# A change to a kernel

A Trainium2 kernel in raw Bass. Each change is traced through the code before it is run; then its result is given, and at the end why.

## The inputs

From the reference program:

~~~python
kernel_name = 'mk_adj_ffn_d2_adj_r2_f5fae4'
~~~

The reference program's inputs, by name, type and shape:

~~~text
x: float32 [1354, 256]
adj: float32 [1354, 1354]
L0_gnn_W: float32 [256]
L0_ffn_ln1_g: float32 [256]
L0_ffn_ln1_b: float32 [256]
L0_ffn_ln2_g: float32 [256]
L0_ffn_ln2_b: float32 [256]
L0_ffn_wq: float32 [256, 256]
L0_ffn_bq: float32 [256]
L0_ffn_wk: float32 [256, 256]
L0_ffn_bk: float32 [256]
L0_ffn_wv: float32 [256, 256]
L0_ffn_bv: float32 [256]
L0_ffn_wo: float32 [256, 256]
L0_ffn_bo: float32 [256]
L0_ffn_router_w: float32 [256, 8]
L0_ffn_router_b: float32 [8]
L0_ffn_w1: float32 [8, 256, 1024]
L0_ffn_b1: float32 [8, 1024]
L0_ffn_w2: float32 [8, 1024, 256]
L0_ffn_b2: float32 [8, 256]
L1_gnn_W: float32 [256, 256]
L1_gnn_attn_l: float32 [256, 1]
L1_gnn_attn_r: float32 [256, 1]
L1_ffn_Wg: float32 [256, 8]
L1_ffn_bg: float32 [8]
L1_ffn_W1: float32 [8, 256, 1024]
L1_ffn_b1: float32 [8, 1024]
L1_ffn_W2: float32 [8, 1024, 256]
L1_ffn_b2: float32 [8, 256]
~~~

## The kernel

This version passes the check below. Parts that the changes do not touch are left out, as marked.

~~~python
from contextlib import ExitStack
import numpy as np
import concourse.bass as bass
from concourse import mybir
F32 = mybir.dt.float32
F32R = mybir.dt.float32r
BF16 = mybir.dt.bfloat16
I32 = mybir.dt.int32
ALU = mybir.AluOpType
ACT = mybir.ActivationFunctionType
AX_X = mybir.AxisListType.X
P = 128
N = 1354
D = 256
DT = D // P
T = -(-N // P)
NP = T * P
LAST = N - (T - 1) * P
H = 8
DK = D // H
QC = 452
QB = 4
THIRDS = 3
COVER = THIRDS * QC
PARTS = (4, 4, 3)
NC4 = NP // QB
KB = 3
KC = 452
E = 8
F = 1024
FT = F // P
CAP = int(np.ceil(N * 1.6 / E))
CAPP = CAP + CAP % 2
CT = -(-CAPP // P)
CREM = CAPP - (CT - 1) * P
# ... lines 36 to 38 left out
WCOLS = DT * F + FT * D + FT + DT
# ... lines 40 to 42 left out
FAR = 1.0e6
UNDER = -87.3365
EPS = 1e-5
SCALE = float(1.0 / np.sqrt(np.float32(DK)))
GA = 8
GB = T - GA
X_PARTS = ((0, 4), (4, 8), (8, T))
C_ID = 0
C_TRI = C_ID + P
C_VALID = C_TRI + P
C_LT = C_VALID + T
C_OFF = C_LT + E * E
C_LE = C_OFF + E
C_K = C_LE + E * E
C_TILE = C_K + T
C_END = C_TILE + TILES1 + 1
V_G1, V_B1, V_G2, V_B2, V_BQ, V_BK = (2 * i for i in range(6))
V_RB, V_GB = 12, 13
V_END = 14
# ... lines 62 to 74 left out
def build_program(nc, a, out):
    with ExitStack() as ctx:
# ... lines 77 to 80 left out
        def place(name, shape, dtype=F32, parts=P):
            offsets[name] = cursor[0]
            size = int(np.prod(shape)) * (2 if dtype == BF16 else 4)
            t = nc.alloc_sbuf_tensor_at(name, [parts] + list(shape), dtype, offset=cursor[0])
            cursor[0] += -(-size // 32) * 32
            assert cursor[0] <= top, (name, cursor[0], top)
            return t
# ... lines 88 to 135 left out
        tile_expert = place("tile_expert", [TILES1 + 1], I32)
        zeros = place("zeros", [D])
        arena = cursor[0]
        assert arena + E * W1COLS * 4 <= top, (arena, top)
        w_l1 = place("w_l1", [E, W1COLS])
        half_l1 = arena + 4 * W1COLS * 4
        cursor[0] = arena
        adj0 = [place(f"adj0_{i}", [NP]) for i in range(3)]
        cursor[0] = arena
        w_l0 = [place(f"w_l0_{i}", [WCOLS]) for i in range(2)]
        attn_at = cursor[0]
        v_all = place("v_all", [T, D])
        v_st = [place(f"v_st{i}", [T, 2 * DK]) for i in range(2)]
        q_st = [place(f"q_st{i}", [NP], F32R) for i in range(3)]
        k_st = [place(f"k_st{i}", [NP], F32R) for i in range(3)]
        expo = [place(f"expo{i}", [QC]) for i in range(8)]
        ctx_raw = [place(f"ctx_raw{i}", [QC]) for i in range(2)]
        den_even = place("den_even", [DT, COVER])
        den_odd = place("den_odd", [DT, COVER])
        mx4 = place("mx4", [T, KB])
        negm = place("negm", [T])
        m_hl = place("m_hl", [2 * T], F32R)
        m_rows = place("m_rows", [P], F32R, 2 * T)
        cursor[0] = offsets["expo0"]
        proj = [place(f"proj{i}", [NC4]) for i in range(2)]
        proj_hi = [place(f"proj_hi{i}", [NC4], F32R) for i in range(2)]
        proj_lo = [place(f"proj_lo{i}", [NC4], F32R) for i in range(2)]
        assert cursor[0] <= offsets["ctx_raw0"]
        cursor[0] = attn_at
        xs0 = [place(f"xs0_{i}", [CT, D]) for i in range(2)]
        w_hi = [place(f"w_hi{i}", [B1AT], F32R) for i in range(2)]
        w_lo = [place(f"w_lo{i}", [B1AT], F32R) for i in range(2)]
        b_l0 = [place(f"b_l0_{i}", [FT + DT]) for i in range(2)]
        xs_t_all = place("xs_t_all", [DT, CAPP])
        xs_hi = place("xs_hi", [DT, CAPP], F32R)
        xs_lo = place("xs_lo", [DT, CAPP], F32R)
        h0 = [place(f"h0_{i}", [CAPP]) for i in range(2)]
        h_lo = place("h_lo", [FT, CAPP], F32R)
        y0_t = place("y0_t", [DT, CAPP])
# ... lines 175 to 198 left out
        ident = const[:, C_ID:C_ID + P]
# ... lines 200 to 215 left out
        ps = ctx.enter_context(nc.psum_tensor("ps", [P, 8, 512], F32))
        def normed_dve(k, t=T - 1):
            return (k - 1) * ((T + 1) // 2) + t // 2 + 1
        def normed_act(k, t=T - 1):
            return (k - 1) * (T // 2) + (t + 1) // 2
        def scratch(name, shape):
            return nc.dram_tensor(name, shape, F32, kind="Internal").ap()
# ... lines 223 to 225 left out
        def sem(name):
            return ctx.enter_context(nc.semaphore(name))
# ... lines 228 to 258 left out
        s_s1 = sem("max_slot_filled")
        s_mx = sem("max_slot_emptied")
# ... lines 261 to 264 left out
        s_exp = sem("exp_ready")
        s_av = sem("attn_product_done")
        s_cr = sem("ctx_third_copied")
# ... lines 268 to 270 left out
        s_ctx = sem("ctx_normed")
# ... lines 272 to 285 left out
        s_w0 = [sem(f"w_l0_loaded{i}") for i in range(2)]
# ... lines 287 to 353 left out
        W2 = slice(DT * F, B1AT)
        hg_flat = u_or_h[:, 0:T * D]
        UNITS = THIRDS * T
        CHUNKS = T * KB
        WTS = 16 * 7
        PRIMED = 1
        primed = [s_exp, s_av, s_cr, *s_cout, s_h0, s_hlo, s_y0_ps, s_yt, s_yo_ps, s_yo, *s_ys,
                  s_g1, s_y1_ps, s_y1, s_y1o]
        block = ctx.enter_context(nc.Block())
        GROUPS = [range(third * T + sum(PARTS[:n]), third * T + sum(PARTS[:n + 1]))
                  for third in range(H * THIRDS) for n in range(len(PARTS))]
        TURN = [(h + 1) * CHUNKS + h + min(2, (H - 1 - h) * CHUNKS) for h in range(H)]
        SLOTS = H * CHUNKS + H
        def chunk_of(slot):
            return divmod(slot - sum(at < slot for at in TURN), CHUNKS)
        FILL = TURN[0] + 7
        AHEAD = 8
        def slots_by(phase):
            return min(SLOTS, FILL + -(-SLOTS * (phase + 1) // len(GROUPS)) + min(phase + 1, AHEAD))
        YT_AT = 3
        @block.sync
        def _(sp):
            for n, (lo, hi) in enumerate(X_PARTS):
                sp.dma_start(x_res[:, lo:hi, :], a["x"][lo * P:hi * P, :].rearrange("(t p) d -> p t d", p=P)).then_inc(s_x[n], 16)
            sp.dma_start(const[:, :], a["const"]).then_inc(s_const, 16)
            sp.dma_start(rows[:, :, :].rearrange("p a d -> p (a d)"),
                         a["rows"].partition_broadcast(P)).then_inc(s_const, 16)
            adj = a["adj_t"].rearrange("(t p) n -> t p n", p=P)
            for j in range(3):
                sp.dma_start(adj0[j][:, :], adj[j]).then_inc(s_adj0[j], 16)
            for name, dst in (("vecs", vecs[:, :]), ("w_attn", w_attn[:, :, :, :]), ("w_graph", w_graph[:, :, 0:D]),
                              ("w_graph_t", w_graph_t[:, :, :]), ("attn_lr", attn_lr[:, :, :]),
                              ("w_router", w_router[:, :, :, :]), ("b2_l1", b2_l1[:, :])):
                sp.dma_start(dst, a[name]).then_inc(s_wts, 16)
            def load_row(slots, loaded, readers, j, k):
                sp.wait_ge(readers, j - 2)
                sp.dma_start(slots[k][:, :], adj[j]).then_inc(loaded[k], 16)
            with sp.Fori(0, (T - 3) // 3) as i:
                for k in range(3):
                    load_row(adj0, s_adj0, s_g0_row, i * 3 + (3 + k), k)
            for j in range(3 + (T - 3) // 3 * 3, T):
                load_row(adj0, s_adj0, s_g0_row, j, j % 3)
            sp.wait_ge(s_zero, 1)
            sp.dma_start(xs0_d.rearrange("(k p) d -> p k d", p=P),
                         zeros[:, None, :].to_broadcast([P, SLOTS0 // P, D])).then_inc(s_zfill, 16)
            sp.dma_start(xs1_d.rearrange("(k p) d -> p k d", p=P),
                         zeros[:, None, :].to_broadcast([P, TILES1, D])).then_inc(s_zfill, 16)
            sp.wait_ge(s_g0_row, T)
            for e in range(2):
                sp.dma_start(w_l0[e][:, :], a["w_l0"][e]).then_inc(s_w0[e], 16)
            for n, (hi_d, lo_d, mt, c) in enumerate(qk_chunks):
                there = (slice(mt * P, mt * P + P), slice(c * NC4, c * NC4 + NC4))
                sp.wait_ge(s_qk_hi, n + 1)
                sp.dma_start(hi_d[there], proj_hi[n % 2].bitcast(F32)[:, :]).then_inc(s_qk_out[n % 2], 16)
                sp.wait_ge(s_qk_lo, n + 1)
                sp.dma_start(lo_d[there], proj_lo[n % 2].bitcast(F32)[:, :]).then_inc(s_qk_out[n % 2], 16)
            for k in range(2):
                sp.wait_ge(s_qk_out[k], 16 * len(qk_chunks))
            def load_stack(h):
                k, rows_at = h % 3, slice(h * DK, (h + 1) * DK)
                for b, src in enumerate((q_hi_d, q_hi_d, q_lo_d)):
                    sp.dma_start(q_st[k].bitcast(F32)[b * DK:(b + 1) * DK, :], src[rows_at, :]).then_inc(s_stack[k], 16)
                for b, src in enumerate((k_hi_d, k_lo_d, k_hi_d)):
                    sp.dma_start(k_st[k].bitcast(F32)[b * DK:(b + 1) * DK, :], src[rows_at, :]).then_inc(s_stack[k], 16)
            def load_values(k, h):
                sp.dma_start(v_st[k][:, :, 0:DK], v_all[:, :, h * DK:(h + 1) * DK]).then_inc(s_v_st[k], 16)
            def load_max(h):
                sp.wait_ge(s_mx, TURN[h] + 1)
                sp.dma_start(q_st[h % 3].bitcast(F32)[3 * DK:3 * DK + 2, :].rearrange("c (t p) -> c t p", p=P),
                             m_rows.bitcast(F32)[:, :]).then_inc(s_mload[h % 3], 16)
            load_stack(0)
            load_stack(1)
# ... lines 426 to 429 left out
            load_max(0)
            def store_third(h, third):
                rows_at = slice((h % 4) * DK, (h % 4 + 1) * DK)
                cols = slice(third * QC, (third + 1) * QC)
                n = h * THIRDS + third
                if n == 0:
                    sp.wait_ge(s_pad, 1)
                sp.wait_ge(s_cr, PRIMED + n + 1)
                for b, dst in enumerate((ctx_even, den_even, ctx_odd, den_odd)):
                    sp.dma_start(dst[rows_at, h // 4, cols],
                                 ctx_raw[n % 2][b * DK:(b + 1) * DK, :]).then_inc(s_cout[n % 2], 16)
            for h in range(H):
                if h >= 1:
                    if h + 2 < H:
                        sp.wait_ge(s_s2, h * UNITS)
                        load_stack(h + 2)
                    store_third(h - 1, 2)
                    if h + 1 < H:
                        load_values((h + 1) % 2, h + 1)
                store_third(h, 0)
                store_third(h, 1)
                if h + 1 < H:
                    load_max(h + 1)
            store_third(H - 1, 2)
            def load_xs0(k, e):
                sp.dma_start(xs0[k][:, 0:CT - 1, :], xs0_d[bass.ds(e * CAPP, (CT - 1) * P), :]
                             .rearrange("(c p) d -> p c d", p=P)).then_inc(s_xs0[k], 16)
                sp.dma_start(xs0[k][0:CREM, CT - 1, :],
                             xs0_d[bass.ds(e * CAPP + (CT - 1) * P, CREM), :]).then_inc(s_xs0[k], 16)
            sp.wait_ge(s_scat, 16 * T)
            load_xs0(0, 0)
            load_xs0(1, 1)
            def experts(i, last):
                for k in range(2):
                    e = i * 2 + k
                    if not last:
                        sp.wait_ge(s_w1lo, e + 1)
                        sp.wait_ge(s_w2lo, e + 1)
                        sp.dma_start(w_l0[k][:, :], a["w_l0"][bass.ds(e + 2, 1), :, :]
                                     .rearrange("a p n -> p (a n)")).then_inc(s_w0[k], 16)
                        sp.wait_ge(s_xt_ps, e + 1)
                        load_xs0(k, e + 2)
# ... lines 472 to 498 left out
            def store_y1(t):
                sp.wait_ge(s_y1, PRIMED + t + 1)
                sp.dma_start(ys1_d[bass.ds(t * P, P), :], y1t[:, :]).then_inc(s_y1o, 16)
# ... lines 502 to 515 left out
        def _(pool):
            for s in primed:
                pool.sem_inc(s, PRIMED)
            pool.memset(zeros[:, :], 0.0).then_inc(s_zero, 1)
            pool.memset(ones[:, :], 1.0).then_inc(s_ones, 1)
            pool.memset(v_all[:, T - 1, :], 0.0).then_inc(s_vz, 1)
            for k in range(2):
                pool.memset(v_st[k][:, 0:T - 1, DK:2 * DK], 1.0).then_inc(s_vz, 1)
                pool.memset(v_st[k][:, T - 1, DK:2 * DK], 0.0).then_inc(s_vz, 1)
            pool.wait_ge(s_vz, 5)
            for k in range(2):
                pool.memset(v_st[k][0:LAST, T - 1, DK:2 * DK], 1.0).then_inc(s_vz, 1)
            for k in range(3):
                pool.memset(k_st[k].bitcast(F32)[3 * DK:3 * DK + 2, :], 1.0).then_inc(s_kone, 1)
            pool.wait_ge(s_vz, 7)
            pool.wait_ge(s_kone, 3)
            pool.wait_ge(s_v_ps, T)
            pool.memset(ctx_even[:, :, COVER:NP], 0.0).then_inc(s_pad, 1)
            pool.wait_ge(s_zfill, 32)
            pool.wait_ge(s_norm_dve, normed_dve(3))
            pool.wait_ge(s_norm_act, normed_act(3))
            pool.wait_ge(s_idx, 1)
            for t in range(T):
                pool.indirect_dma_start(
                    out=xs0_d[:, :], out_offset=bass.IndirectOffsetOnAxis(ap=idx[:, 0, t:t + 1], axis=0),
                    in_=nat[:, t, :], in_offset=None, bounds_check=SLOTS0 - 1, oob_is_err=False).then_inc(s_scat, 16)
            pool.wait_ge(s_u2, T)
            pool.tensor_tensor(x_res[:, :, :], x_res[:, :, :], u[:, :, :], ALU.add).then_inc(s_x1u, 1)
            pool.wait_ge(s_scat, 16 * T)
            pool.memset(nat[:, :, :], 0.0).then_inc(s_gz, 1)
            pool.wait_ge(s_gz, 1)
            for k in range(2):
                pool.wait_ge(s_ys[k], PRIMED + 32 * (E // 2))
            for t in range(T):
                pool.indirect_dma_start(
                    out=nat[:, t, :], out_offset=None, in_=ys0_d[:, :],
                    in_offset=bass.IndirectOffsetOnAxis(ap=idx[:, 0, t:t + 1], axis=0),
                    bounds_check=SLOTS0 - 1, oob_is_err=False).then_inc(s_gath[t], 16)
            pool.wait_ge(s_norm_dve, normed_dve(5))
            pool.wait_ge(s_norm_act, normed_act(5))
            pool.wait_ge(s_idx, 3)
            for n in range(2):
                for t in range(T):
                    pool.indirect_dma_start(
                        out=xs1_d[:, :], out_offset=bass.IndirectOffsetOnAxis(ap=idx[:, n, t:t + 1], axis=0),
                        in_=nat[:, t, :], in_offset=None, bounds_check=SLOTS1 - 1,
                        oob_is_err=False).then_inc(s_scat1, 16)
            pool.wait_ge(s_scat1, 2 * 16 * T)
            pool.memset(nat[:, :, :], 0.0).then_inc(s_gz, 1)
            pool.memset(u[:, :, :], 0.0).then_inc(s_gz, 1)
            pool.wait_ge(s_gz, 3)
            pool.wait_ge(s_y1o, PRIMED + 16 * TILES1)
            for t in range(T):
                for n, dst in enumerate((nat, u)):
                    pool.indirect_dma_start(
                        out=dst[:, t, :], out_offset=None, in_=ys1_d[:, :],
                        in_offset=bass.IndirectOffsetOnAxis(ap=idx[:, n, t:t + 1], axis=0),
                        bounds_check=SLOTS1 - 1, oob_is_err=False).then_inc(s_gath[t], 16)
        @block.scalar
        def _(act):
            def root(k):
                act.wait_ge(s_var, k)
                act.activation(std[:, :], var[:, :], ACT.Sqrt).then_inc(s_std, 1)
            def turned(r, g, b):
                for n in range(3):
                    lo, hi = 4 * n * P, min(4 * n + 4, T) * P
                    act.wait_ge(s_tr, 6 * r + 2 * n + 1)
                    if g is None:
                        act.activation(nt[:, 0, lo:hi], ps[:, 2 * n, 0:hi - lo], ACT.Identity).then_inc(s_tr_act, 1)
                    else:
                        act.activation(nt[:, 0, lo:hi], ps[:, 2 * n, 0:hi - lo], ACT.Identity,
                                       bias=vecs[:, b:b + 1], scale=vecs[:, g:g + 1]).then_inc(s_tr_act, 1)
            def normed(k, src, dst):
                act.wait_ge(s_rstd, k)
                for t in range(1, T, 2):
                    act.activation(dst[:, t, :], src[:, t, :], ACT.Identity, bias=shift[:, t:t + 1],
                                   scale=rstd[:, t:t + 1]).then_inc(s_norm_act, 1)
            root(1)
            normed(1, x_res, nat)
# ... lines 595 to 605 left out
                real = N - c * NC4 if pads else NC4
                last = act.activation(proj[n % 2][:, 0:real], ps[:, n % 8, 0:real], ACT.Identity,
                                      bias=vecs[:, v + mt:v + mt + 1])
                if pads:
                    last = act.activation(proj[n % 2][:, real:NC4], ps[:, (n - c) % 8, 0:NC4 - real], ACT.Identity,
                                          bias=vecs[:, v + mt:v + mt + 1])
                last.then_inc(s_qk_raw, 1)
            def exps(g):
                act.wait_ge(s_s2, g + 1)
                if g >= 8:
                    act.wait_ge(s_av, PRIMED + g - 7)
                act.activation(expo[g % 8][:, :], ps[:, 3 + g % 3, 0:QC], ACT.Exp, scale=SCALE).then_inc(s_exp, 1)
            def copy_third(n):
                act.wait_ge(s_av, PRIMED + (n + 1) * T)
                act.wait_ge(s_cout[n % 2], PRIMED + n // 2 * 64)
                act.activation(ctx_raw[n % 2][:, :], ps[:, 6 + n % 2, 0:QC], ACT.Identity).then_inc(s_cr, 1)
            for t in range(T):
                act.activation(u[:, t, :], x_res[:, t, :], ACT.Identity, bias=shift_u[:, t:t + 1],
                               scale=rstd_u[:, t:t + 1]).then_inc(s_u1, 1)
            for j, group in enumerate(GROUPS):
                for g in group:
                    exps(g)
                if j and j % len(PARTS) == 0:
                    copy_third(j // len(PARTS) - 1)
            copy_third(H * THIRDS - 1)
            def weights_high(k, loaded):
                act.wait_ge(s_w0[k], loaded)
                for w in (W1, W2):
                    act.activation(w_hi[k][:, w], w_l0[k][:, w], ACT.Identity).then_inc(s_whi, 1)
            act.wait_ge(s_ctx, 4)
            weights_high(0, 16)
            root(4)
            normed(3, u, nat)
            turned(1, V_G2, V_B2)
            act.wait_ge(s_lg, 2)
            act.activation(probs[:, :, :], lg[:, :, :], ACT.Exp).then_inc(s_pexp, 1)
            def rows_out(e, k, written):
                act.wait_ge(s_yo_ps, PRIMED + e + 1)
                act.wait_ge(s_ys[k], PRIMED + written)
                act.activation(y0[k][:, 0:2, :], ps[:, 6, :].rearrange("p (s d) -> p s d", d=D), ACT.Identity)
                act.activation(y0[k][0:CREM, 2, :], ps[0:CREM, 7, 0:D], ACT.Identity).then_inc(s_yo, 1)
            def expert0(i, k, first=False, more=True):
                e = i * 2 + k
                act.wait_ge(s_w1lo, e + 1)
                for f in range(FT):
                    act.wait_ge(s_h0_ps, e * FT + (f + 1))
                    act.wait_ge(s_hlo, PRIMED + e * FT + max(f - 1, 0))
                    act.activation(h0[f % 2][:, :], ps[:, 2 + f % 2, 0:CAPP], ACT.Gelu,
                                   bias=b_l0[k][:, f:f + 1]).then_inc(s_h0, 1)
# ... lines 655 to 682 left out
            act.activation(fg[:, 0, :], agap[:, :], ACT.Exp)
            act.activation(fg[:, 1, :], agap[:, :], ACT.Exp, scale=0.2).then_inc(s_pqfg, 1)
            for n in range(3):
                lo, hi = 4 * n * P, min(4 * n + 4, T) * P
# ... lines 687 to 689 left out
            def positive(j, k):
                act.activation(wgt[k][:, :], pq_rows[:, 0, :], ACT.Identity,
                               scale=fg[:, 0, bass.ds(j, 1)]).then_inc(s_t1, 1)
            act.wait_ge(s_pqfg, 1)
            for j in range(2):
# ... lines 695 to 699 left out
            for n in range(2):
                act.wait_ge(s_elu, n + 1)
                lo, hi = ((0, GA), (GA, T))[n]
                ef = hg_flat[:, lo * D:hi * D] if n else elu_exp[:, :]
                act.activation(ef, ef, ACT.Exp).then_inc(s_eexp, 1)
            root(6)
            normed(5, x_res, nat)
            turned(3, None, None)
            act.wait_ge(s_lg, 4)
            act.activation(probs[:, :, :], lg[:, :, :], ACT.Exp).then_inc(s_pexp, 1)
            act.wait_ge(s_te, 1)
            act.wait_ge(s_w1, 32)
            def gelu1(t):
                e = act.value_load(tile_expert[0:1, bass.ds(t, 1)], min_val=0, max_val=E - 1)
                act.wait_ge(s_h1t_ps, t + 1)
                act.wait_ge(s_y1_ps, PRIMED + t)
                for f in range(FT):
                    last = act.activation(h1[:, f, :], ps[:, 4 + f // 4, (f % 4) * P:(f % 4 + 1) * P],
                                          ACT.Gelu_apprx_tanh, bias=w_l1[:, bass.ds(e, 1), B1AT + f])
                last.then_inc(s_h1, 1)
# ... lines 720 to 722 left out
        def _(pe):
            def turn(r, k):
                for n in range(3):
                    pe.wait_ge(s_norm_dve, normed_dve(k, min(4 * n + 3, T - 1)))
                    pe.wait_ge(s_norm_act, normed_act(k, min(4 * n + 3, T - 1)))
                    for c in range(DT):
                        for t in range(4 * n, min(4 * n + 4, T)):
                            last = pe.transpose(ps[:, 2 * n + c, (t - 4 * n) * P:(t - 4 * n + 1) * P],
                                                nat[:, t, c * P:(c + 1) * P], ident)
                        last.then_inc(s_tr, 1)
            def turned(r):
                pe.wait_ge(s_tr_act, 3 * r + 3)
                pe.wait_ge(s_tr_dve, 3 * r + 3)
            def graph0(j, k, first, last):
                pe.wait_ge(s_hid, j + 1)
                for t in range(T):
                    mm = pe.matmul(ps[:, t // 2, (t % 2) * D:(t % 2 + 1) * D], adj0[k][:, t * P:(t + 1) * P],
                                   nat[:, j, :] if first else nat[:, bass.ds(j, 1), :].rearrange("p a d -> p (a d)"),
                                   start=first and t % 2 == 0, stop=last, skip_group_check=True)
                mm.then_inc(s_g0_row, 1)
# ... lines 743 to 745 left out
            with pe.Fori(0, 3) as i:
                for k in range(3):
                    pe.wait_ge(s_adj0[(2 + k) % 3], i * 16 + (16 if k == 0 else 32))
                    graph0(i * 3 + (2 + k), (2 + k) % 3, False, False)
            pe.wait_ge(s_const, 32)
# ... lines 751 to 762 left out
                if t < 8:
                    pe.wait_ge(s_qk_raw, 8 + 4 * (t // 4) + 4)
                else:
                    pe.wait_ge(s_v, t - 7)
                for kt in range(DT):
                    mm = pe.matmul(ps[:, t % 8, 0:D], nt[:, kt, t * P:(t + 1) * P], w_attn[:, 2, kt, :],
                                   start=kt == 0, stop=kt == DT - 1)
                mm.then_inc(s_v_ps, 1)
            def fill_slot(i):
                if i >= 3:
                    pe.wait_ge(s_mx, i - 2)
                if i in TURN:
                    pe.wait_ge(s_hl, TURN.index(i) + 1)
                    pe.transpose(ps[0:2 * T, i % 3, 0:P], m_hl.bitcast(F32)[:, :], ident).then_inc(s_s1, 1)
                else:
                    h, n = chunk_of(i)
                    if n == 0:
                        pe.wait_ge(s_stack[h % 3], h // 3 * 96 + 96)
                    pe.matmul(ps[:, i % 3, 0:KC], q_st[h % 3][0:3 * DK, (n // KB) * P:(n // KB + 1) * P],
                              k_st[h % 3][0:3 * DK, (n % KB) * KC:(n % KB + 1) * KC],
                              start=True, stop=True).then_inc(s_s1, 1)
            def scores(g):
                h, m = divmod(g, UNITS)
                third, kt = divmod(m, T)
                if m == 0:
                    pe.wait_ge(s_mload[h % 3], h // 3 * 16 + 16)
                if g >= 3:
                    pe.wait_ge(s_exp, PRIMED + g - 2)
                pe.matmul(ps[:, 3 + g % 3, 0:QC], k_st[h % 3][0:3 * DK + 2, kt * P:(kt + 1) * P],
                          q_st[h % 3][0:3 * DK + 2, third * QC:(third + 1) * QC],
                          start=True, stop=True).then_inc(s_s2, 1)
            def values(g, side, lo, hi):
                h, kt = g // UNITS, g % T
                at = 2 * DK * side
                return pe.matmul(ps[at:at + 2 * DK, 6 + g // T % 2, lo:hi], v_st[h % 2][:, kt, :], expo[g % 8][:, lo:hi],
                                 start=kt < 2, stop=kt == T - 1, skip_group_check=True)
            def group_values(group):
                first = group[0]
                if first % UNITS == 0:
                    pe.wait_ge(s_v_st[first // UNITS % 2], first // UNITS // 2 * 16 + 16)
                if first % T == 0 and first >= 2 * T:
                    pe.wait_ge(s_cr, PRIMED + first // T - 1)
                pe.wait_ge(s_exp, PRIMED + group[-1] + 1)
                for g in group:
                    if g % T == T - 1:
                        values(g, 0, 0, QC // 2)
                        values(g, 1, QC // 2, QC).then_inc(s_av, 1)
                    else:
                        values(g, g % T % 2, 0, QC).then_inc(s_av, 1)
            pe.wait_ge(s_v, T)
            pe.wait_ge(s_kone, 3)
            pe.wait_ge(s_vz, 7)
            for i in range(FILL):
                fill_slot(i)
            for g in GROUPS[0]:
                scores(g)
            for j, group in enumerate(GROUPS):
                slots = list(range(slots_by(j - 1) if j else FILL, slots_by(j)))
                for g in GROUPS[j + 1] if j + 1 < len(GROUPS) else ():
                    if slots:
                        fill_slot(slots.pop(0))
                    scores(g)
                for i in slots:
                    fill_slot(i)
                group_values(group)
            for t in range(T):
                pe.wait_ge(s_ctx, 2 + min((t * P + P - 1) // QC, THIRDS - 1))
                if t >= 8:
                    pe.wait_ge(s_u2, t - 7)
                for kt in range(DT):
                    mm = pe.matmul(ps[:, t % 8, 0:D], nt[:, kt, t * P:(t + 1) * P], w_attn[:, 3, kt, :],
                                   start=kt == 0, stop=kt == DT - 1)
                mm.then_inc(s_wo, 1)
            def route(layer):
                for c in range(QB):
                    for kt in range(DT):
                        mm = pe.matmul(ps[0:E, 2 + c, 0:NC4], w_router[:, layer, kt, :],
# ... lines 840 to 859 left out
            def xs_in(k, e, need):
                pe.wait_ge(s_xs0[k], need)
                pe.wait_ge(s_xt, e)
                for c in range(DT):
                    for s in range(CT):
                        w = P if s < CT - 1 else CREM
                        mm = pe.transpose(ps[:, c, s * P:s * P + w], xs0[k][0:w, s, c * P:(c + 1) * P],
                                          const[0:w, C_ID:C_ID + w])
                mm.then_inc(s_xt_ps, 1)
            def exact(out, k, at, hi, lo, first, last):
                w_cols = slice(at, at + P)
                pe.matmul(out, w_hi[k][:, w_cols], hi, start=first, stop=False)
                pe.matmul(out, w_hi[k][:, w_cols], lo, start=False, stop=False)
                return pe.matmul(out, w_lo[k][:, w_cols], hi, start=False, stop=last)
            def rows_out(e):
                pe.wait_ge(s_yt, PRIMED + e + 1)
                pe.wait_ge(s_yo, PRIMED + e)
                for s in range(CT):
                    w = P if s < CT - 1 else CREM
                    for c in range(DT):
                        mm = pe.transpose(ps[0:w, 6 + s // 2, (s % 2) * D + c * P:(s % 2) * D + (c + 1) * P],
                                          y0_t[:, c, s * P:s * P + w], ident)
                mm.then_inc(s_yo_ps, 1)
            def expert0(i, k, first=False, more=True):
                e = i * 2 + k
                pe.wait_ge(s_w1lo, e + 1)
                pe.wait_ge(s_xt, e + 1)
                for f in range(FT):
                    pe.wait_ge(s_h0, PRIMED + e * FT + max(f - 1, 0))
                    for kt in range(DT):
                        mm = exact(ps[:, 2 + f % 2, 0:CAPP], k, kt * F + f * P, xs_hi[:, kt, :], xs_lo[:, kt, :],
# ... lines 891 to 928 left out
            pe.wait_ge(s_am, 1)
            pe.transpose(ps[0:1, 7, 0:P], a_max[:, :], ident).then_inc(s_am_t, 1)
            pe.wait_ge(s_am1, 1)
            pe.matmul(ps[:, 6, 0:1], ones[0:1, :], a_max1[:, :], start=True, stop=True).then_inc(s_am_bc, 1)
            pe.wait_ge(s_diag, 2)
            for n in range(3):
                w = (min(4 * n + 4, T) - 4 * n) * P
                for c in range(2):
                    at = c * T + 4 * n
                    pe.matmul(ps[:, 2 * n + c, 0:w], ones[:, :],
                              diag[:, at:at + w // P, :], start=True, stop=True).then_inc(s_pqr, 1)
            pe.wait_ge(s_hg, T)
            def graph1(j, k, first):
                for t in range(GA):
                    mm = pe.matmul(ps[:, t, 0:D + 2], wgt[k][:, t * P:(t + 1) * P],
                                   hg[:, j, :] if first else hg[:, bass.ds(j, 1), :].rearrange("p a d -> p (a d)"),
                                   start=first, stop=False, skip_group_check=True)
                mm.then_inc(s_g1, 1)
# ... lines 947 to 975 left out
            def xs1_in(t):
                pe.wait_ge(s_x1l, t * 16 + 16)
                pe.wait_ge(s_x1t, t)
                for c in range(DT):
                    mm = pe.transpose(ps[:, 0, c * P:(c + 1) * P], x1t[:, c * P:(c + 1) * P], ident)
                mm.then_inc(s_x1_ps, 1)
            def up1(t):
                e = pe.value_load(tile_expert[0:1, bass.ds(t, 1)], min_val=0, max_val=E - 1)
                pe.wait_ge(s_x1t, t + 1)
                pe.wait_ge(s_h1pre, t)
                for b in range(2):
                    for kt in range(DT):
                        at = kt * F + b * 512
                        mm = pe.matmul(ps[:, 2 + b, :], x1t_t[:, kt, :],
                                       w_l1[:, bass.ds(e, 1), at:at + 512].rearrange("p a n -> p (a n)"),
                                       start=kt == 0, stop=kt == DT - 1)
                mm.then_inc(s_h1_ps, 1)
            def h1_turn(t):
                pe.wait_ge(s_h1pre, t + 1)
                pe.wait_ge(s_h1, t)
                for f in range(FT):
                    mm = pe.transpose(ps[:, 4 + f // 4, (f % 4) * P:(f % 4 + 1) * P], h1pre[:, f * P:(f + 1) * P], ident)
                mm.then_inc(s_h1t_ps, 1)
            def down1(t):
                e = pe.value_load(tile_expert[0:1, bass.ds(t, 1)], min_val=0, max_val=E - 1)
                pe.wait_ge(s_h1, t + 1)
                pe.wait_ge(s_y1, PRIMED + t)
                for f in range(FT):
                    at = DT * F + f * D
                    mm = pe.matmul(ps[:, 6, 0:D], h1[:, f, :],
                                   w_l1[:, bass.ds(e, 1), at:at + D].rearrange("p a n -> p (a n)"),
                                   start=f == 0, stop=f == FT - 1)
                mm.then_inc(s_y1_ps, 1)
# ... lines 1009 to 1022 left out
        def _(dve):
            steps = [0]
            def step(ins):
                steps[0] += 1
                ins.then_inc(s_step, 1)
                dve.wait_ge(s_step, steps[0])
            roots = [0]
            def inverse_root(v, out):
                roots[0] += 1
                dve.tensor_scalar(var[:, :], v, EPS, None, ALU.add).then_inc(s_var, 1)
                dve.wait_ge(s_std, roots[0])
                step(dve.reciprocal(out[:, :], std[:, :]))
            def minus_mean(factor, out):
                return dve.scalar_tensor_tensor(out=out[:, :], in0=mv[:, :, 0], scalar=-1.0, in1=factor[:, :],
                                                op0=ALU.mult, op1=ALU.mult)
            def moments():
                for t in range(T):
                    last = dve.bn_aggr(mv[:, t, :], stats[:, t, :])
                step(last)
            def apply(t, src, dst):
                return dve.tensor_scalar(dst[:, t, :], src[:, t, :], mv[:, t, 0:1], rstd[:, t:t + 1],
                                         ALU.subtract, ALU.mult)
            def normed(src, dst, masked=False):
                moments()
                inverse_root(mv[:, :, 1], rstd)
                minus_mean(rstd, shift).then_inc(s_rstd, 1)
                for t in range(0, T, 2):
                    last = apply(t, src, dst)
                    if masked and t == T - 1:
                        step(last)
                        last = dve.tensor_scalar(dst[:, t, :], dst[:, t, :], valid[:, t:t + 1], None, ALU.mult)
                    last.then_inc(s_norm_dve, 1)
            def turned(r, g, b):
                for n in range(3):
                    lo, hi = 4 * n * P, min(4 * n + 4, T) * P
                    dve.wait_ge(s_tr, 6 * r + 2 * n + 2)
                    src = ps[:, 2 * n + 1, 0:hi - lo]
                    if g is None:
                        dve.tensor_copy(nt[:, 1, lo:hi], src).then_inc(s_tr_dve, 1)
                    else:
                        dve.tensor_scalar(nt[:, 1, lo:hi], src, vecs[:, g + 1:g + 2], vecs[:, b + 1:b + 2],
                                          ALU.mult, ALU.add).then_inc(s_tr_dve, 1)
# ... lines 1065 to 1109 left out
                w = P if t < T - 1 else LAST
                dve.wait_ge(s_v_ps, t + 1)
                dve.tensor_tensor(v_all[0:w, t, :], ps[0:w, t % 8, 0:D], rows[0:w, 0, :], ALU.add).then_inc(s_v, 1)
            def empty_slot(i):
                dve.wait_ge(s_s1, i + 1)
                if i in TURN:
                    h = TURN.index(i)
                    if h >= 1:
                        dve.wait_ge(s_mload[(h - 1) % 3], (h - 1) // 3 * 16 + 16)
                    dve.tensor_copy(m_rows[:, :], ps[0:2 * T, i % 3, 0:P]).then_inc(s_mx, 1)
                else:
                    h, n = chunk_of(i)
                    dve.tensor_reduce(mx4[:, n // KB, n % KB:n % KB + 1], ps[:, i % 3, 0:KC], AX_X, ALU.max).then_inc(s_mx, 1)
                    if n == CHUNKS - 1:
                        neg_max(h, i)
            def neg_max(h, i):
                dve.wait_ge(s_mx, i + 1)
                dve.tensor_reduce(negm[:, :], mx4[:, :, :], AX_X, ALU.max).then_inc(s_mq, 1)
                dve.wait_ge(s_mq, h * 2 + 1)
                dve.tensor_scalar(m_hl[:, 0:T], negm[:, :], -1.0, None, ALU.mult).then_inc(s_mq, 1)
                dve.wait_ge(s_mq, h * 2 + 2)
                dve.scalar_tensor_tensor(out=m_hl[:, T:2 * T], in0=negm[:, :], scalar=-1.0, in1=m_hl.bitcast(F32)[:, 0:T],
                                         op0=ALU.mult, op1=ALU.subtract).then_inc(s_hl, 1)
            norms = [0]
            def normalize(c, cols, placed):
                def then(ins):
                    norms[0] += 1
                    ins.then_inc(s_cn, 1)
                    dve.wait_ge(s_cn, norms[0])
                for n in placed:
                    dve.wait_ge(s_cout[n % 2], PRIMED + 64 * (n // 2 + 1))
                then(dve.tensor_tensor(den_even[:, c, cols], den_even[:, c, cols], den_odd[:, c, cols], ALU.add))
                dve.tensor_tensor(ctx_even[:, c, cols], ctx_even[:, c, cols], ctx_odd[:, c, cols], ALU.add)
                then(dve.reciprocal(den_even[:, c, cols], den_even[:, c, cols]))
                dve.tensor_tensor(ctx_even[:, c, cols], ctx_even[:, c, cols], den_even[:, c, cols],
                                  ALU.mult).then_inc(s_ctx, 1)
# ... lines 1146 to 1154 left out
            def add_out(t):
                dve.wait_ge(s_wo, t + 1)
                dve.tensor_tensor(u[:, t, :], u[:, t, :], ps[:, t % 8, 0:D], ALU.add).then_inc(s_u2, 1)
                if t >= 1:
                    dve.wait_ge(s_u2, t)
                    dve.bn_stats(stats[:, t - 1, :], u[:, t - 1, :])
# ... lines 1161 to 1169 left out
            def over_e(v):
                return v[:, :, None].to_broadcast([P, T, E])
            def choose(layer):
# ... lines 1173 to 1179 left out
                step(dve.tensor_tensor(lg[:, :, :], lg[:, :, :], over_e(top1), ALU.subtract))
                dve.tensor_scalar(lg[:, :, :], lg[:, :, :], UNDER, None, ALU.max).then_inc(s_lg, 1)
                dve.wait_ge(s_lg, 2 * layer + 2)
                lj = lg[:, :, :, None].to_broadcast([P, T, E, E])
# ... lines 1184 to 1194 left out
            def row_number(dst, n):
                step(dve.tensor_scalar(skip[:, :], dst[:, :], 0.0, FAR, ALU.is_equal, ALU.mult))
                step(dve.tensor_tensor(skip[:, :], skip[:, :], dst[:, :], ALU.add))
                dve.tensor_scalar(idx[:, n, :], skip[:, :], -1.0, None, ALU.add).then_inc(s_idx, 1)
# ... lines 1199 to 1208 left out
            def xs_t(e):
                dve.wait_ge(s_xt_ps, e + 1)
                for c in range(DT):
                    last = dve.tensor_scalar(xs_t_all[:, c, :], ps[:, c, 0:CAPP], vecs[:, V_G2 + c:V_G2 + c + 1],
                                             vecs[:, V_B2 + c:V_B2 + c + 1], ALU.mult, ALU.add)
                last.then_inc(s_xs_f, 1)
                dve.wait_ge(s_xs_f, e + 1)
                dve.tensor_copy(xs_hi[:, :, :], xs_t_all[:, :, :]).then_inc(s_xs_hi, 1)
                dve.wait_ge(s_xs_hi, e + 1)
                dve.tensor_tensor(xs_lo[:, :, :], xs_t_all[:, :, :], xs_hi.bitcast(F32)[:, :, :],
                                  ALU.subtract).then_inc(s_xt, 1)
            def first_low(e, k):
                dve.wait_ge(s_whi, e * 2 + 1)
                dve.tensor_copy(b_l0[k][:, :], w_l0[k][:, B1AT:WCOLS])
                dve.tensor_tensor(w_lo[k][:, W1], w_l0[k][:, W1], w_hi[k].bitcast(F32)[:, W1],
                                  ALU.subtract).then_inc(s_w1lo, 1)
            def second_low(e, k):
                dve.wait_ge(s_whi, e * 2 + 2)
                dve.tensor_tensor(w_lo[k][:, W2], w_l0[k][:, W2], w_hi[k].bitcast(F32)[:, W2],
                                  ALU.subtract).then_inc(s_w2lo, 1)
# ... lines 1229 to 1267 left out
            step(dve.tensor_tensor(a12[:, T - 1, 1:2], a12[:, T - 1, 1:2], a_all[:, :], ALU.add))
            dve.tensor_reduce(a_max[:, :], a12[:, :, 1], AX_X, ALU.max).then_inc(s_am, 1)
            dve.wait_ge(s_am_t, 1)
            dve.tensor_reduce(a_max1[:, :], ps[0:1, 7, 0:P], AX_X, ALU.max).then_inc(s_am1, 1)
            dve.wait_ge(s_am_bc, 1)
            step(dve.tensor_copy(a_all[:, :], ps[:, 6, 0:1]))
# ... lines 1274 to 1286 left out
            def weigh(j, k, loaded):
                dve.wait_ge(s_t1, j + 1)
                dve.scalar_tensor_tensor(out=wgt[k][:, :], in0=pq_rows[:, 1, :], scalar=fg[:, 1, bass.ds(j, 1)],
                                         in1=wgt[k][:, :], op0=ALU.mult, op1=ALU.max).then_inc(s_t2, 1)
                dve.wait_ge(s_t2, j + 1)
                dve.wait_ge(s_adj1[k], loaded)
                dve.tensor_tensor(wgt_keep[:, bass.ds(j, 1), :].rearrange("p a n -> p (a n)"), wgt[k][:, GA * P:NP],
                                  adj1[k][:, GA * P:NP], ALU.mult)
                dve.tensor_tensor(wgt[k][:, 0:GA * P], wgt[k][:, 0:GA * P], adj1[k][:, 0:GA * P],
                                  ALU.mult).then_inc(s_w, 1)
# ... lines 1297 to 1301 left out
            def settle(n, banks, tiles):
                (b0, b1), (lo, hi) = banks, tiles
                step(dve.tensor_scalar(den[:, lo:hi], ps[:, b0:b1, D], 1.0e-9, None, ALU.add))
                step(dve.reciprocal(den[:, lo:hi], den[:, lo:hi]))
                for t in range(lo, hi):
                    dve.tensor_scalar(z[:, t, :], ps[:, b0 + t - lo, 0:D], den[:, t:t + 1], None,
                                      ALU.mult).then_inc(s_z, 1)
            def elu(n, lo, hi):
                dve.wait_ge(s_z, hi)
                zf = z[:, lo:hi, :].rearrange("p t d -> p (t d)")
                ef = hg_flat[:, lo * D:hi * D] if n else elu_exp[:, :]
                xf = x_res[:, lo:hi, :].rearrange("p t d -> p (t d)")
                dve.tensor_scalar(ef, zf, 0.0, None, ALU.min).then_inc(s_elu, 1)
                dve.wait_ge(s_eexp, n + 1)
                step(dve.scalar_tensor_tensor(out=zf, in0=zf, scalar=0.0, in1=ef, op0=ALU.max, op1=ALU.add))
                step(dve.scalar_tensor_tensor(out=xf, in0=zf, scalar=-1.0, in1=xf, op0=ALU.add, op1=ALU.add))
                for t in range(lo, hi):
                    last = dve.bn_stats(stats[:, t, :], x_res[:, t, :])
                return last
# ... lines 1321 to 1375 left out
            def x1_copy(t):
                dve.wait_ge(s_x1_ps, t + 1)
                dve.wait_ge(s_h1_ps, t)
                dve.tensor_copy(x1t_t[:, :, :], ps[:, 0, 0:DT * P].rearrange("p (c n) -> p c n", n=P)).then_inc(s_x1t, 1)
            def h1_copy(t):
                dve.wait_ge(s_h1_ps, t + 1)
                dve.wait_ge(s_h1t_ps, t)
                dve.tensor_copy(h1pre[:, :].rearrange("p (b n) -> p b n", b=2), ps[:, 2:4, :]).then_inc(s_h1pre, 1)
            def y1_copy(t):
                dve.wait_ge(s_y1_ps, PRIMED + t + 1)
                dve.wait_ge(s_y1o, PRIMED + t * 16)
                dve.tensor_copy(y1t[:, :], ps[:, 6, 0:D]).then_inc(s_y1, 1)
# ... lines 1388 to 1405 left out
def _tiles(w):
    return w.reshape(-1, P, w.shape[-1]).transpose(1, 0, 2)
def _columns(v):
    return v.reshape(-1, P).T
def _experts(w1, b1, w2, b2):
    one = [np.concatenate([_tiles(w1[e]).reshape(P, -1), _tiles(w2[e]).reshape(P, -1), _columns(b1[e])]
                          + ([_columns(b2[e])] if b2 is not None else []), axis=1) for e in range(E)]
    return np.stack(one)
def kernel(**inputs):
# ... lines 1415 to 1422 left out
    for at, name in ((V_G1, "ln1_g"), (V_B1, "ln1_b"), (V_G2, "ln2_g"), (V_B2, "ln2_b"), (V_BQ, "bq"), (V_BK, "bk")):
# ... lines 1424 to 1443 left out
    aps = {k: nc.dram_tensor(k, v.shape, mybir.dt.from_np(v.dtype), kind="ExternalInput").ap() for k, v in arrays.items()}
    out = nc.dram_tensor("out", (N, D), F32, kind="ExternalOutput").ap()
# ... lines 1446 to 1448 left out
~~~

## The check

Each version is built for the chip and then run in the instruction-level simulator with its race detector on. The run must end, and the outputs must be finite and agree with the reference within bounds. A version can fail by a data race, a semaphore race, a deadlock, NaN or inf, wrong values, a read of memory that it has not written, or a refusal by the build. The simulator fills memory that was never written with NaN and refuses most reads of bytes that still belong to an earlier tile.

## Change 1, to the kernel above

~~~diff
--- before.py
+++ after.py
@@ -22,7 +22,7 @@
 QB = 4
 THIRDS = 3
 COVER = THIRDS * QC
-PARTS = (4, 4, 3)
+EXPOS = 20
 NC4 = NP // QB
 KB = 3
 KC = 452
@@ -142,13 +142,13 @@
         cursor[0] = arena
         adj0 = [place(f"adj0_{i}", [NP]) for i in range(3)]
         cursor[0] = arena
-        w_l0 = [place(f"w_l0_{i}", [WCOLS]) for i in range(2)]
+        w_l0 = [place("w_l0_0", [WCOLS])]
         attn_at = cursor[0]
         v_all = place("v_all", [T, D])
         v_st = [place(f"v_st{i}", [T, 2 * DK]) for i in range(2)]
         q_st = [place(f"q_st{i}", [NP], F32R) for i in range(3)]
         k_st = [place(f"k_st{i}", [NP], F32R) for i in range(3)]
-        expo = [place(f"expo{i}", [QC]) for i in range(8)]
+        expo = [place(f"expo{i}", [QC]) for i in range(EXPOS)]
         ctx_raw = [place(f"ctx_raw{i}", [QC]) for i in range(2)]
         den_even = place("den_even", [DT, COVER])
         den_odd = place("den_odd", [DT, COVER])
@@ -162,6 +162,7 @@
         proj_lo = [place(f"proj_lo{i}", [NC4], F32R) for i in range(2)]
         assert cursor[0] <= offsets["ctx_raw0"]
         cursor[0] = attn_at
+        w_l0.append(place("w_l0_1", [WCOLS]))
         xs0 = [place(f"xs0_{i}", [CT, D]) for i in range(2)]
         w_hi = [place(f"w_hi{i}", [B1AT], F32R) for i in range(2)]
         w_lo = [place(f"w_lo{i}", [B1AT], F32R) for i in range(2)]
@@ -360,16 +361,16 @@
         primed = [s_exp, s_av, s_cr, *s_cout, s_h0, s_hlo, s_y0_ps, s_yt, s_yo_ps, s_yo, *s_ys,
                   s_g1, s_y1_ps, s_y1, s_y1o]
         block = ctx.enter_context(nc.Block())
-        GROUPS = [range(third * T + sum(PARTS[:n]), third * T + sum(PARTS[:n + 1]))
-                  for third in range(H * THIRDS) for n in range(len(PARTS))]
+        GROUPS = [range(n * T, (n + 1) * T) for n in range(H * THIRDS)]
         TURN = [(h + 1) * CHUNKS + h + min(2, (H - 1 - h) * CHUNKS) for h in range(H)]
         SLOTS = H * CHUNKS + H
         def chunk_of(slot):
             return divmod(slot - sum(at < slot for at in TURN), CHUNKS)
         FILL = TURN[0] + 7
+        MAX_BANKS = (0, 1, 2, 7)
         AHEAD = 8
         def slots_by(phase):
-            return min(SLOTS, FILL + -(-SLOTS * (phase + 1) // len(GROUPS)) + min(phase + 1, AHEAD))
+            return min(SLOTS, FILL + AHEAD + -(-SLOTS * (phase + 1) // len(GROUPS)))
         YT_AT = 3
         @block.sync
         def _(sp):
@@ -399,8 +400,7 @@
             sp.dma_start(xs1_d.rearrange("(k p) d -> p k d", p=P),
                          zeros[:, None, :].to_broadcast([P, TILES1, D])).then_inc(s_zfill, 16)
             sp.wait_ge(s_g0_row, T)
-            for e in range(2):
-                sp.dma_start(w_l0[e][:, :], a["w_l0"][e]).then_inc(s_w0[e], 16)
+            sp.dma_start(w_l0[0][:, :], a["w_l0"][0]).then_inc(s_w0[0], 16)
             for n, (hi_d, lo_d, mt, c) in enumerate(qk_chunks):
                 there = (slice(mt * P, mt * P + P), slice(c * NC4, c * NC4 + NC4))
                 sp.wait_ge(s_qk_hi, n + 1)
@@ -447,10 +447,12 @@
                     if h + 1 < H:
                         load_values((h + 1) % 2, h + 1)
                 store_third(h, 0)
-                store_third(h, 1)
                 if h + 1 < H:
                     load_max(h + 1)
+                store_third(h, 1)
             store_third(H - 1, 2)
+            sp.wait_ge(s_av, PRIMED + H * UNITS)
+            sp.dma_start(w_l0[1][:, :], a["w_l0"][1]).then_inc(s_w0[1], 16)
             def load_xs0(k, e):
                 sp.dma_start(xs0[k][:, 0:CT - 1, :], xs0_d[bass.ds(e * CAPP, (CT - 1) * P), :]
                              .rearrange("(c p) d -> p c d", p=P)).then_inc(s_xs0[k], 16)
@@ -612,21 +614,21 @@
                 last.then_inc(s_qk_raw, 1)
             def exps(g):
                 act.wait_ge(s_s2, g + 1)
-                if g >= 8:
-                    act.wait_ge(s_av, PRIMED + g - 7)
-                act.activation(expo[g % 8][:, :], ps[:, 3 + g % 3, 0:QC], ACT.Exp, scale=SCALE).then_inc(s_exp, 1)
+                if g >= EXPOS:
+                    act.wait_ge(s_av, PRIMED + g - EXPOS + 1)
+                act.activation(expo[g % EXPOS][:, :], ps[:, 3 + g % 3, 0:QC], ACT.Exp, scale=SCALE).then_inc(s_exp, 1)
             def copy_third(n):
                 act.wait_ge(s_av, PRIMED + (n + 1) * T)
                 act.wait_ge(s_cout[n % 2], PRIMED + n // 2 * 64)
-                act.activation(ctx_raw[n % 2][:, :], ps[:, 6 + n % 2, 0:QC], ACT.Identity).then_inc(s_cr, 1)
+                act.activation(ctx_raw[n % 2][:, :], ps[:, 6, 0:QC], ACT.Identity).then_inc(s_cr, 1)
             for t in range(T):
                 act.activation(u[:, t, :], x_res[:, t, :], ACT.Identity, bias=shift_u[:, t:t + 1],
                                scale=rstd_u[:, t:t + 1]).then_inc(s_u1, 1)
             for j, group in enumerate(GROUPS):
                 for g in group:
                     exps(g)
-                if j and j % len(PARTS) == 0:
-                    copy_third(j // len(PARTS) - 1)
+                if j:
+                    copy_third(j - 1)
             copy_third(H * THIRDS - 1)
             def weights_high(k, loaded):
                 act.wait_ge(s_w0[k], loaded)
@@ -769,16 +771,16 @@
                                    start=kt == 0, stop=kt == DT - 1)
                 mm.then_inc(s_v_ps, 1)
             def fill_slot(i):
-                if i >= 3:
-                    pe.wait_ge(s_mx, i - 2)
+                if i >= 4:
+                    pe.wait_ge(s_mx, i - 3)
                 if i in TURN:
                     pe.wait_ge(s_hl, TURN.index(i) + 1)
-                    pe.transpose(ps[0:2 * T, i % 3, 0:P], m_hl.bitcast(F32)[:, :], ident).then_inc(s_s1, 1)
+                    pe.transpose(ps[0:2 * T, MAX_BANKS[i % 4], 0:P], m_hl.bitcast(F32)[:, :], ident).then_inc(s_s1, 1)
                 else:
                     h, n = chunk_of(i)
                     if n == 0:
                         pe.wait_ge(s_stack[h % 3], h // 3 * 96 + 96)
-                    pe.matmul(ps[:, i % 3, 0:KC], q_st[h % 3][0:3 * DK, (n // KB) * P:(n // KB + 1) * P],
+                    pe.matmul(ps[:, MAX_BANKS[i % 4], 0:KC], q_st[h % 3][0:3 * DK, (n // KB) * P:(n // KB + 1) * P],
                               k_st[h % 3][0:3 * DK, (n % KB) * KC:(n % KB + 1) * KC],
                               start=True, stop=True).then_inc(s_s1, 1)
             def scores(g):
@@ -794,16 +796,16 @@
             def values(g, side, lo, hi):
                 h, kt = g // UNITS, g % T
                 at = 2 * DK * side
-                return pe.matmul(ps[at:at + 2 * DK, 6 + g // T % 2, lo:hi], v_st[h % 2][:, kt, :], expo[g % 8][:, lo:hi],
+                return pe.matmul(ps[at:at + 2 * DK, 6, lo:hi], v_st[h % 2][:, kt, :], expo[g % EXPOS][:, lo:hi],
                                  start=kt < 2, stop=kt == T - 1, skip_group_check=True)
             def group_values(group):
                 first = group[0]
                 if first % UNITS == 0:
                     pe.wait_ge(s_v_st[first // UNITS % 2], first // UNITS // 2 * 16 + 16)
-                if first % T == 0 and first >= 2 * T:
-                    pe.wait_ge(s_cr, PRIMED + first // T - 1)
-                pe.wait_ge(s_exp, PRIMED + group[-1] + 1)
+                if first >= T:
+                    pe.wait_ge(s_cr, PRIMED + first // T)
                 for g in group:
+                    pe.wait_ge(s_exp, PRIMED + g + 1)
                     if g % T == T - 1:
                         values(g, 0, 0, QC // 2)
                         values(g, 1, QC // 2, QC).then_inc(s_av, 1)
@@ -814,16 +816,17 @@
             pe.wait_ge(s_vz, 7)
             for i in range(FILL):
                 fill_slot(i)
-            for g in GROUPS[0]:
-                scores(g)
-            for j, group in enumerate(GROUPS):
-                slots = list(range(slots_by(j - 1) if j else FILL, slots_by(j)))
-                for g in GROUPS[j + 1] if j + 1 < len(GROUPS) else ():
+            def next_scores(phase):
+                slots = list(range(slots_by(phase - 1) if phase >= 0 else FILL, slots_by(phase)))
+                for g in GROUPS[phase + 1] if phase + 1 < len(GROUPS) else ():
                     if slots:
                         fill_slot(slots.pop(0))
                     scores(g)
                 for i in slots:
                     fill_slot(i)
+            next_scores(-1)
+            for j, group in enumerate(GROUPS):
+                next_scores(j)
                 group_values(group)
             for t in range(T):
                 pe.wait_ge(s_ctx, 2 + min((t * P + P - 1) // QC, THIRDS - 1))
@@ -1116,10 +1119,10 @@
                     h = TURN.index(i)
                     if h >= 1:
                         dve.wait_ge(s_mload[(h - 1) % 3], (h - 1) // 3 * 16 + 16)
-                    dve.tensor_copy(m_rows[:, :], ps[0:2 * T, i % 3, 0:P]).then_inc(s_mx, 1)
+                    dve.tensor_copy(m_rows[:, :], ps[0:2 * T, MAX_BANKS[i % 4], 0:P]).then_inc(s_mx, 1)
                 else:
                     h, n = chunk_of(i)
-                    dve.tensor_reduce(mx4[:, n // KB, n % KB:n % KB + 1], ps[:, i % 3, 0:KC], AX_X, ALU.max).then_inc(s_mx, 1)
+                    dve.tensor_reduce(mx4[:, n // KB, n % KB:n % KB + 1], ps[:, MAX_BANKS[i % 4], 0:KC], AX_X, ALU.max).then_inc(s_mx, 1)
                     if n == CHUNKS - 1:
                         neg_max(h, i)
             def neg_max(h, i):
~~~

### Trace

1. The diff, hunk by hunk.
   - `PARTS` goes; `EXPOS = 20` arrives.
   - `w_l0` keeps only slot 0 before `attn_at`; `expo` grows from 8 to 20 buffers; `w_l0_1` is placed at `attn_at`.
   - `GROUPS` becomes 24 ranges of 11; `MAX_BANKS = (0, 1, 2, 7)`; `slots_by` changes.
   - SP: the load of `w_l0[1]` moves after the attention, behind `s_av`; `load_max(h + 1)` moves before `store_third(h, 1)`.
   - ACT: `exps` rings over 20; `copy_third` reads bank 6 only and runs after each group.
   - PE: `fill_slot` uses four banks; `values` uses bank 6 only; `group_values` waits on `s_cr` and per-`g` `s_exp`; `next_scores` runs one third ahead.
   - DVE: `empty_slot` reads `MAX_BANKS[i % 4]`.

2. Space. T = 11, NP = 1408, WCOLS = 4106, so one `w_l0` takes 16448 bytes. From `attn_at`: v_all 11264, v_st 5632, q_st 16896, k_st 16896, expo 20 × 1808 = 36160, ctx_raw 3616, den 2 × 10848 = 21696, then 160 + 64 + 96 + 512. That is 112992, and 129440 from the arena. `assert arena + E * W1COLS * 4 <= top` already covers at least 8 × 4104 × 4 = 131328 bytes. It fits.

3. Do early writes hit `adj0`, which spans arena bytes 0..16896? v_all now starts at 16448, so 448 bytes overlap adj0[2]. The unguarded Pool memset writes `v_all[:, T - 1, :]`, at 16448 + 10240 = 26688, and v_st starts at 27712; both are clear. Tile 0 of v_all is written by DVE after `s_v_ps`, which PE raises after its graph rows. No conflict there.

4. `w_l0_1` covers v_all and most of v_st. Its load stands behind `sp.wait_ge(s_av, PRIMED + H * UNITS)`, the last of 264 value products. PE read v_st only after `s_v_st`, so the DMAs that read v_all have also landed. xs0, w_hi and w_lo keep their absolute addresses; they now overlay the end of v_st, q_st, k_st, expo and ctx_raw. `weights_high` waits for `s_ctx` 4, and xs0 loads follow on SP after that `s_av` wait. Ordered.

5. The expo ring. `exps(20)` waits `s_av` ≥ PRIMED + 1, so product 0 is done; `exps(263)` waits PRIMED + 244, so product 243 is done. Each is the previous user of its slot.

6. Does running a third ahead deadlock? Before values 0, PE issues scores 0..21; score 21 needs `s_exp` PRIMED + 19, and exps 0..18 need no product. Middle: scores of group j + 1 need exps up to 11j + 18, which needs 11j − 1 products, and groups before j give 11j. Copy j − 1 stands on ACT after the exps of group j, and its products precede phase j. At the last phase there is no group 24, so no scores remain; copy 23 follows copy 22. No cycle.

7. The moved `load_max`. TURN[1] = 69; `slots_by(0)` = 62 and `slots_by(1)` = 73, so slot 69 is filled in phase 1. Generally TURN[h+1] = 34h + 69 (271 for the last), inside phase 3h + 1, before the scores of head h + 1 in phase 3h + 2. Copy 3h + 3 is the first that needs `store_third(h, 1)`, and comes later. The q_st stack was reloaded earlier on SP. Loads of later stacks also precede their first slots: stack 3 is asked for at slot 101, in phase 4, and its `s_s2` gate of 33 is met in phase 1.

8. Four max banks. Slot i waits `s_mx` ≥ i − 3, so slot i − 4 is emptied; `fill_slot` and `empty_slot` use the same index. Bank 7's earlier owner is V tile 7, closed by `pe.wait_ge(s_v, T)`. Scores keep banks 3 to 5.

9. Bank 6 inside the loop: group j waits `s_cr` ≥ PRIMED + j, that is copies 0..j − 1. For j = 23 that is copy 22. Products on the two sides occupy partitions 0–63 and 64–127, distinct quadrants, so `start=kt < 2` clears only its own side. Correct within the loop.

10. What follows the last group on bank 6? `copy_third(23)` reads `ps[:, 6, 0:QC]` on ACT after `s_av` PRIMED + 264. PE goes on to the output projection, `ps[:, t % 8, 0:D]`, with `pe.wait_ge(s_ctx, 2 + min((t * P + P - 1) // QC, THIRDS - 1))`. At t = 6: 895 // 452 = 1, so the wait is `s_ctx` ≥ 3. At t = 7: 1023 // 452 = 2, so it is 4.

11. Does `s_ctx` ≥ 3 imply copy 23? The thresholds 2, 3, 4 follow query thirds 0, 1, 2 of the second channel half, whose last stores are n = 21, 22, 23. The `normalize` calls are left out, but the projection of tile 6 touches columns 768..895, within third 1, which needs store 22. Store 22 is on `s_cout[0]`, behind copy 22 only; store 23 is on `s_cout[1]`. Before the change copy 23 read bank 6 + 23 % 2 = 7, which t = 7 protects with `s_ctx` ≥ 4, and copy 22 read bank 6, which t = 6 protects with 3. Moving copy 23 to bank 6 removes that match.

12. Does any other edge close it? PE's last `s_cr` wait is PRIMED + 23, copy 22. The `s_u2` wait begins at t = 8. Its `s_exp` waits cover exponentials, which precede copy 23 on ACT. Nothing printed puts copy 23 before the t = 6 matmul. Both touch columns 0..255 of all partitions of bank 6. The Trainium skill's PSUM page says a TensorE write against a ScalarE read in one bank and quadrant must be guarded by a semaphore, and that the hardware does not arbitrate.

13. Weighing. By likely timing copy 23 finishes before PE gets through t = 0..5, so values may well come out right, but no wait orders the pair and a race detector looks for that order. The remaining doubt is the unprinted `placed` lists: a wait on store 23 before the third `s_ctx` increment would close it. Space, rings and progress close. The forecast is an unordered bank 6 access between `copy_third(23)` and output tile 6.

Verdict before the run: it fails with a data race (chance of passing: 17 in 100).

### Result

The version failed with a data race.

~~~text
PsumBankConflict: PSUM bank conflict (core 0): PE WRITE(ps) and the earlier Activation READ(ps) both use PSUM bank 6, partitions 0-31, and nothing orders them: the earlier instruction is Activation instruction #333 and engine PE is only synchronized with Activation instructions through #332.
Prior Instruction I-1909 : ACT Activation wait:S[ctx_third_placed1]>=705 out=[dt.float32@ctx_raw1_132_set:[[452, 128], [1, 452]]] in=[dt.float32@ps_set+3072:[[4096, 128], [1, 452]], 0, 1, 0] func=ActivationFunctionType.Identity  update:S[ctx_third_copied]++1
Current Instruction I-4319 :  PE Matmult wait:S[ctx_normed]>=3 out=[dt.float32@ps_set+3072:[[4096, 128], [1, 256]]] in=[dt.float32@w_attn_59_set+1536:[[2048, 128], [1, 256]], dt.float32@nt_52_set+768:[[2816, 128], [1, 128]]] start_tensor_calc=True stop_tensor_calc=False tile_size=(128, 128) tile_position=(0, 0) 
~~~

## Trying a fix

Steps 10 to 12 found this fault. Activation instruction #333, I-1909, is copy 23 reading bank 6 (ps offset 3072). PE I-4319, tile 6 of the output projection, overwrites that bank behind `ctx_normed` >= 3 only and knows Activation through #332.

~~~diff
--- before.py
+++ after.py
@@ -831,4 +831,6 @@
             for t in range(T):
                 pe.wait_ge(s_ctx, 2 + min((t * P + P - 1) // QC, THIRDS - 1))
+                if t == 6:
+                    pe.wait_ge(s_cr, PRIMED + H * THIRDS)
                 if t >= 8:
                     pe.wait_ge(s_u2, t - 7)
~~~

`s_cr` reaches PRIMED + 24 only when copy 23 completes, so tile 6 now follows its read of bank 6. Copy 23 needs the 264 products, already issued, and store 21, so no cycle arises. Bank 7 is last used by slot 271, whose emptying precedes the `s_ctx` increments on DVE. The remaining risk is a second fault hidden behind this one, chiefly in the moved weight slot or a left-out line that touches those bytes. Chance of passing: 86 in 100.

The patched version passed the check.

The run confirms that the added `s_cr` wait cures the fault and adds no deadlock; the patched version was not run on a chip. It keeps the whole change and gives up only the overlap of copy 23 with tile 6, which is the fault itself; the later tiles already wait for `s_ctx` 4, likely reached through store 23. The forecast's "precedes the `s_ctx` increments on DVE" guessed at left-out calls.

## Why change 1 failed

The deciding rule is the Trainium skill's on PSUM: accesses by two engines to one bank and quadrant need a semaphore, because the hardware does not arbitrate. In the passing kernel copy 23 read bank 7, where tile 7 waits for one count more, likely reached through store 23. An overlap on a chip would raise an error and most likely spoil the read; whether a chip overlaps the two was not run.

The trace in hindsight. The trace's forecast was right. The deciding steps 10, 11 and 12 hold.

Step 2 miscounts: `place` rounds each size up to 32 bytes, so 452 floats take 1824 bytes, not 1808. The `expo` buffers take 36480, `ctx_raw` 3648, and the sums are 113344 and 129792, not 112992 and 129440. That is still under 131328, so its conclusion that it fits stands.

Step 11 rested on the left-out `placed` lists; the result settles that a wait for the third `s_ctx` increment does not cover copy 23. The pass of the patched version also supports the closures in steps 2 to 9 for the check. Step 13's view that values may well come out right was not tested.

To carry over. When a change folds alternating PSUM banks into one, recheck the first reuse of that bank after the loop: its wait may cover only the copy that formerly held the bank, not the new last one.
